# A change to a kernel

A Trainium2 kernel in Tile for eight cores. Each change is traced through the code before it is run; then its result is given, and at the end why.

## The inputs

From the reference program:

~~~python
kernel_name = 'mk_prb_d2_jaxref_r8_9c1601'
~~~

The reference program's inputs, by name, type and shape, before any split over the cores:

~~~text
L0_attn_hidden_states: bfloat16 [2, 1024, 256]
L0_attn_q_w: bfloat16 [256, 256]
L0_attn_q_b: bfloat16 [256]
L0_attn_k_w: bfloat16 [256, 256]
L0_attn_k_b: bfloat16 [256]
L0_attn_v_w: bfloat16 [256, 256]
L0_attn_v_b: bfloat16 [256]
L0_attn_o_w: bfloat16 [256, 256]
L0_attn_o_b: bfloat16 [256]
L0_ffn_W_up: bfloat16 [1024, 256]
L0_ffn_W_gate: bfloat16 [1024, 256]
L0_ffn_W_down: bfloat16 [256, 1024]
L1_attn_q_w: bfloat16 [256, 256]
L1_attn_k_w: bfloat16 [256, 256]
L1_attn_v_w: bfloat16 [256, 256]
L1_attn_q_b: bfloat16 [256]
L1_attn_k_b: bfloat16 [256]
L1_attn_v_b: bfloat16 [256]
L1_attn_out_w: bfloat16 [256, 256]
L1_attn_out_b: bfloat16 [256]
L1_ffn_SU_ug: bfloat16 [256]
L1_ffn_SU_dp: bfloat16 [1024]
L1_ffn_Wscale_ug: bfloat16 [2048]
L1_ffn_Wscale_dp: bfloat16 [256]
L1_ffn_W_up: bfloat16 [1024, 256]
L1_ffn_W_gate: bfloat16 [1024, 256]
L1_ffn_W_down: bfloat16 [256, 1024]
~~~

## The kernel

This version passes the check below. Parts that the changes do not touch are left out, as marked.

~~~python
import ml_dtypes
import numpy as np
from concourse import mybir
import concourse.bass as bass
AF = mybir.ActivationFunctionType
OP = mybir.AluOpType
AX = mybir.AxisListType
BF = mybir.dt.bfloat16
F32 = mybir.dt.float32
ALL = ("core_a", "core_b", "hbm")
GROUPS = [list(range(8))]
def input_shard_spec():
    spec = {"L0_attn_hidden_states": ("core_a", ("core_b", "hbm"), None)}
    for n in ("L0_attn_q_w", "L0_attn_k_w", "L0_attn_v_w", "L0_attn_o_w",
              "L1_attn_q_w", "L1_attn_k_w", "L1_attn_v_w", "L1_attn_out_w",
              "L0_ffn_W_up", "L0_ffn_W_gate",
              "L1_ffn_W_up", "L1_ffn_W_gate", "L1_ffn_W_down"):
        spec[n] = (ALL, None)
    spec["L0_ffn_W_down"] = (None, ALL)
    spec["L1_ffn_Wscale_dp"] = (ALL,)
    return spec
def _hadamard(n):
    h = np.ones((1, 1), np.float32)
    while h.shape[0] < n:
        h = np.block([[h, h], [h, -h]])
    return h.astype(np.float32)
def kernel(tc, ins, outs):
    nc = tc.nc
    V, S, G, PE, SP = nc.vector, nc.scalar, nc.gpsimd, nc.tensor, nc.sync
    out = outs[0]
    of = out[:, :, :].flatten_outer_dims()
    p = np.arange(128)
    h128 = _hadamard(128)
    eye = np.eye(128, dtype=np.float32)
    blk = (p[:, None] // 16 == p[None, :] // 16).astype(np.float32)
    cst_a = nc.inline_tensor(np.concatenate([eye, -eye], 1).astype(ml_dtypes.bfloat16), name="cst_a")
    sel = np.zeros((128, 2, 128), np.float32)
    for jp in range(2):
        for c in range(4):
            for d in range(16):
                sel[16 * (4 * jp + c) + d, jp, 32 * c + d] = 1.0
    cst_b = nc.inline_tensor(np.concatenate([blk, h128, -h128, sel.reshape(128, 256)], 1).astype(ml_dtypes.bfloat16), name="cst_b")
    inv = 1.0 / 10000.0 ** (np.arange(0, 16, 2, dtype=np.float32) / 16)
    ang = np.arange(1024, dtype=np.float32)[None, :] * inv[p % 8][:, None].astype(np.float32)
    sgn = np.where(p % 16 < 8, -1.0, 1.0)[:, None]
    rope = np.zeros((128, 4, 2, 256), np.float32)
    rope[:, :, 0, :] = np.cos(ang).reshape(128, 4, 256)
    rope[:, :, 1, :] = (np.sin(ang) * sgn).reshape(128, 4, 256)
    rope_d = nc.inline_tensor(rope.transpose(1, 0, 2, 3).copy(), name="rope_tab")
    ET = mybir.EngineType
    with tc.sbuf_pool(name="sb", bufs=1) as sb, \
            tc.manual_schedule(engines={ET.PE, ET.Activation, ET.DVE, ET.Pool, ET.SP}):
        def T(shape, dt, name):
            return sb.tile(shape, dt, name=name)
        def mm(o, l, r, first, last=False):
            PE.matmul(o, lhsT=l, rhs=r, start=first, stop=last, skip_group_check=True)
        def fl(ap):
            return ap.rearrange("p a b -> p (a b)")
        LQ, LK, SHIFT = 745.0, 330.0, 45.0
        gshape = {"efl": [128, 8, 6], "ekr": [128, 8, 512], "easum": [128, 8, 3], "e0": [128, 8, 8, 32], "e2u": [128, 8, 256], "e2g": [128, 8, 256],
                  "ekv": [128, 8, 34], "e2b": [128, 8, 256], "e1": [128, 12, 8, 32], "e3a": [128, 8, 512], "ek0": [128, 8, 256],
                  "ev": [128, 8, 512], "ek1": [128, 8, 256], "e3b": [128, 8, 256], "fin0": [128, 8, 256],
                  "fin1": [128, 8, 256], "fin2": [128, 8, 256]}
        gat = {n: T(sh, F32 if n in ("easum", "ekv", "efl") else BF, n) for n, sh in gshape.items()}
        cctx = tc.collective(replica_groups=GROUPS, shared_outs=[t[:] for t in gat.values()], sems=len(gat))
        cc = cctx.__enter__()
        gsem = dict(zip(gat, cc.sems))
        def bcast(n, src, pat="R p f -> S p R f", dst=None):
            dst = gat[n][:] if dst is None else dst
            cc.remote_dma_broadcast_einops(dst, src, remote_sem=gsem[n], repeat=pat)
            cc.wait_inc(gsem[n], 16, acquire=[dst])
        u0 = T([128, 3, 256], BF, "u0")
        SP.dma_start(out=u0[:, 0, :], in_=ins["L0_ffn_W_up"][:, :])
        SP.dma_start(out=u0[:, 1, :], in_=ins["L0_ffn_W_gate"][:, :])
        SP.dma_start(out=u0[:, 2, :].rearrange("p (t e) -> p t e", t=2),
                     in_=ins["L0_ffn_W_down"][:, :].rearrange("(t p) e -> p t e", p=128))
        ca = T([128, 256], BF, "ca")
        SP.dma_start(out=ca[:], in_=cst_a[:, :])
        wn0 = T([128, 256], BF, "wn0")
        x = T([128, 2, 256], BF, "x")
        SP.dma_start(out=x[:], in_=ins["L0_attn_hidden_states"][0, :, :].rearrange("(t p) d -> p t d", p=128))
        for i, n in enumerate(("q", "k", "v", "o")):
            (SP, SP, G, G)[i].dma_start(out=wn0[32 * i:32 * i + 32, :], in_=ins[f"L0_attn_{n}_w"][:, :])
        cbm = T([128, 640], BF, "cbm")
        ident, nident = ca[:, 0:128], ca[:, 128:256]
        mask, had, nhad = cbm[:, 0:128], cbm[:, 128:256], cbm[:, 256:384]
        rowb = T([128, 8, 256], BF, "rowb")
        V.memset(rowb[:], 0.0)
        rows = {}
        for i, n in enumerate(("L0_attn_k_b", "L0_attn_v_b", "L0_attn_q_b", "L0_attn_o_b", "L1_attn_k_b",
                               "L1_attn_v_b", "L1_attn_q_b", "L1_attn_out_b")):
            rows[n] = rowb[:, i, :]
        def row_dma(n):
            SP.dma_start(out=rows[n][0:1, :], in_=ins[n][:].unsqueeze(0))
        for n in ("L0_attn_k_b", "L0_attn_v_b", "L0_attn_q_b"):
            row_dma(n)
        wn1 = T([128, 256], BF, "wn1")
        for i, n in enumerate(("q", "k", "v", "out")):
            SP.dma_start(out=wn1[32 * i:32 * i + 32, :], in_=ins[f"L1_attn_{n}_w"][:, :])
        u1 = T([128, 2, 256], BF, "u1")
        brA = T([12, 128], BF, "brA")
        SP.dma_start(out=cbm[:], in_=cst_b[:, :])
        SP.dma_start(out=brA[2:4, :], in_=ins["L1_ffn_SU_ug"][:].rearrange("(t p) -> t p", t=2))
        SP.dma_start(out=brA[4:12, :], in_=ins["L1_ffn_SU_dp"][:].rearrange("(t p) -> t p", t=8))
        SP.dma_start(out=u1[:, 0, :], in_=ins["L1_ffn_W_up"][:, :])
        SP.dma_start(out=u1[:, 1, :], in_=ins["L1_ffn_W_gate"][:, :])
        for n in ("L0_attn_o_b", "L1_attn_k_b", "L1_attn_q_b", "L1_attn_v_b"):
            row_dma(n)
        pid_sp = SP.partition_id()
        cs = T([128, 2, 256], F32, "cs")
        pos = SP.snap(pid_sp % 4)
        SP.dma_start(out=cs[:].unsqueeze(0).rearrange("a p b c -> p a b c"),
                     in_=rope_d[bass.ds(pos, 1), :, :, :].rearrange("a p b c -> p a b c"))
        d1 = T([32, 1024], BF, "d1")
        SP.dma_start(out=d1[:], in_=ins["L1_ffn_W_down"][:, :])
        dsc = T([32, 1], BF, "dsc")
        SP.dma_start(out=dsc[:], in_=ins["L1_ffn_Wscale_dp"][:].unsqueeze(1))
        row_dma("L1_attn_out_b")
        wrm = T([128, 512], BF, "wrm")
        V.memset(wrm[:], 0.0)
        ones = T([128, 256], BF, "ones")
        V.memset(ones[:], 0.0)
        V.memset(ones[0:1, :], 1.0)
        rsw = T([128, 2, 256], BF, "rsw")
        V.memset(rsw[:], 0.0)
# ... lines 126 to 142 left out
        psa = tc.psum_pool(name="psa", bufs=1)
        pa = psa.__enter__()
        nps = [0]
        def PS(bank, shape, dt, name):
            nps[0] += 1
            return pa.tile(shape, dt, name=name, tag=f"p{nps[0]}", bufs=1, offset=2048 * bank)
        def warm(n, cols=512, bank=7):
            w = PS(bank, [128, 512], F32, "w")
            for _ in range(n):
                mm(w[:, 0:cols], wrm[:, 0:128], wrm[:, 0:cols], True, True)
        asum = T([128, 3], F32, "asum")
        ajunk = T([128, 3, 256], BF, "ajunk")
# ... lines 155 to 159 left out
        def ln_stat(src, tag, t):
            if t == 0:
                ln[tag] = (T([128, 2, 2], F32, f"mv{tag}"), T([128, 2], F32, f"ve{tag}"), T([128, 2], F32, f"rs{tag}"))
            mv, ve, rs = ln[tag]
            st = T([128, 6], F32, f"st{tag}{t}")
            V.bn_stats(out=st[:], in_=src[t])
            V.bn_aggr(out=mv[:, t, :], in_=st[:])
            V.tensor_scalar(ve[:, t:t + 1], mv[:, t, 1:2], 1e-5, None, OP.add)
            G.tensor_tensor(rs[:, t:t + 1], ve[:, t:t + 1], pwr[:, 0:1], OP.pow)
        def ln_apply(src, tag, mid=None):
            mv, _, rs = ln[tag]
            xn = T([128, 2, 256], BF, f"xn{tag}")
            xt = T([128, 2, 256], BF, f"xt{tag}")
            pt = [PS((3, 4)[kt], [128, 2, 128], BF, f"pt{tag}{kt}") for kt in range(2)]
            for t in range(2):
                V.tensor_scalar(xn[:, t, :], src[t], mv[:, t, 0:1], rs[:, t:t + 1], OP.subtract, OP.mult)
                for kt in range(2):
                    PE.transpose(pt[kt][:, t, :], xn[:, t, 128 * kt:128 * kt + 128], ident)
                if t == 0 and mid:
                    mid()
            S.copy(xt[:, 0, :], fl(pt[0][:]))
            V.tensor_copy(xt[:, 1, :], fl(pt[1][:]))
            return xt
        xs = [x[:, t, :] for t in range(2)]
        warm(6)
        pw0 = PS(0, [128, 2, 128], BF, "pw0")
        for kt in range(2):
            PE.transpose(pw0[:, kt, :], wn0[:, 128 * kt:128 * kt + 128], ident)
        wt0 = T([128, 256], BF, "wt0")
        S.copy(wt0[:], fl(pw0[:]))
# ... lines 190 to 193 left out
        ln_stat(xs, "0", 1)
        warm(1)
        pas = PS(1, [128, 24], F32, "pas")
        mm(pas[:], onesf[:], fl(easum[:]), True, True)
        warm(5)
        tsum = T([128, 3], F32, "tsum")
        V.tensor_reduce(tsum[:], pas[:].rearrange("p (r c) -> p c r", c=3), AX.X, OP.add)
        scl = T([128, 3], F32, "scl")
        V.tensor_scalar(scl[:], tsum[:], 1.0 / 262144.0, 1e-8, OP.mult, OP.add)
        thr = T([128, 2, 3], F32, "thr")
        V.tensor_scalar(thr[:, 0, :], scl[:], 0.5, None, OP.mult)
# ... lines 205 to 209 left out
        def quant_a(i, bank):
            V.tensor_scalar(tq[:, i, 0, :], u0[:, i, :], thr[:, 0, i:i + 1], None, OP.is_gt)
            V.tensor_scalar(tq[:, i, 1, :], u0[:, i, :], thr[:, 1, i:i + 1], None, OP.is_lt)
            pw2 = qps[i] = PS(bank, [128, 2, 128], F32, "pw2")
            for h in range(2):
                mm(pw2[:, h, :], tq[:, i, 0, 128 * h:128 * h + 128], ident, h == 0)
                mm(pw2[:, h, :], tq[:, i, 1, 128 * h:128 * h + 128], nident, False, True)
        def quant_b(i):
            S.copy(wt2[:, i, :], fl(qps[i][:]))
            if i < 2:
                bcast(("e2u", "e2g")[i], wt2[:, i, :])
# ... lines 221 to 229 left out
        def ffn0_mm(i, fp, bank):
            pf = PS(bank, [128, 2, 256], F32, "pf")
            for f in range(2):
                for kt in range(2):
                    mm(pf[:, f, :], e2[i][:, 2 * fp + f, kt, :], xt0[:, kt, :], kt == 0 and f == 0, kt == 1)
            return pf
        ups = {}
        def ffn0_up(fp, bank):
            pf = ffn0_mm(0, fp, bank)
            S.activation(th[:, fp, :], fl(pf[:]), AF.Tanh, scale=hs0)
            ups[fp] = pf
        def ffn0_ta(fp):
            V.scalar_tensor_tensor(ta[:, fp, :], th[:, fp, :], 1.0, fl(ups[fp][:]), OP.add, OP.mult)
        def ffn0_gate_a(fp, bank):
            pf = ffn0_mm(1, fp, bank)
            S.activation(gg[:, fp, :], fl(pf[:]), AF.Copy, scale=cprod[:])
        def ffn0_gate_b(fp):
            V.tensor_tensor(fl(h0[:, 2 * fp:2 * fp + 2, :]), ta[:, fp, :], gg[:, fp, :], OP.mult)
# ... lines 248 to 269 left out
        pm = mask.rearrange("p (a b) -> p a b", b=32)
# ... lines 271 to 274 left out
        G.dma_start(out=brA[0:2, :].unsqueeze(1), in_=wsc[:, bass.ds(pid_g, 1), :])
# ... lines 276 to 281 left out
        for kt in range(2):
# ... lines 283 to 302 left out
        e1v = e1[:].rearrange("p (k m) r c -> p k m (r c)", k=2)
# ... lines 304 to 344 left out
        y0 = [PS((6, 7)[t], [128, 256], F32, f"y0{t}") for t in range(2)]
# ... lines 346 to 348 left out
        def ffn0_down(fs, ts=(0, 1)):
            for f in fs:
                for t in ts:
                    mm(y0[t][:], h0[:, f, 128 * t:128 * t + 128], e2b[:, f, :], False, f == 7)
        kvt = T([128, 34], F32, "kvt")
        V.tensor_reduce(kvt[:], ekv[:, bass.ds(b4, 4), :].rearrange("p r f -> p f r"), AX.X, OP.add)
        kbd = T([128, 2, 8, 17], BF, "kbd")
        V.tensor_tensor(kbd[:], mask.rearrange("p (h e) -> p h e", h=8)[:, :, 0].unsqueeze(1).unsqueeze(3).to_broadcast([128, 2, 8, 17]),
# ... lines 357 to 362 left out
        for t in range(2):
            pn.append(PS((1, 4)[t], [128, 16, 17], F32, f"pn{t}"))
            for m in range(2):
                mm(pn[t][:, 8 * m:8 * m + 8, :], qp[:, m, 128 * t:128 * t + 128], kbd[:, m, :, :], m == 0, True)
        ffn0_gate_a(3, 3)
        for t in range(2):
            V.tensor_scalar(rz0[:, t, :], pn[t][:, :, 16], 1e-6, None, OP.add)
        ffn0_gate_b(1)
        for t in range(2):
# ... lines 372 to 377 left out
        for i in range(2):
            for kt in range(2):
                mm(pu1[:, 2 * i + kt, :], u1[:, i, 128 * kt:128 * kt + 128], du[:, i, :], i == 0 and kt == 0, True)
        ut = T([128, 4, 128], BF, "ut")
        S.copy(ut[:], pu1[:])
# ... lines 383 to 393 left out
        for t in range(2):
            ffn0_down(range(6, 8), (t,))
            for m in range(2):
                mm(y0[t][:], at0[:, m, 128 * t:128 * t + 128], e0v[:, m, 3, :], False, m == 1)
        pd1 = PS(5, [128, 8, 32], F32, "pd1")
        for t in range(8):
            mm(pd1[:, t, :], d1[:, 128 * t:128 * t + 128], dd[:], t == 0, True)
        dt_ = T([128, 256], BF, "dt_")
        S.copy(dt_[:], fl(pd1[:]))
        ph1 = PS(2, [128, 2, 2, 128], F32, "ph1")
        for k2 in range(2):
            for kt in range(2):
                mm(ph1[:, :, k2, :], nhad if (k2 == 1 and kt == 1) else had, utv[:, :, kt, :], k2 == 0 and kt == 0, kt == 1)
        wt3 = T([128, 2, 2, 128], BF, "wt3")
        for k2 in range(2):
            S.activation(wt3[:, :, k2, :], ph1[:, :, k2, :], AF.Copy, scale=su_ug[:, k2:k2 + 1])
        e3a = gat["e3a"]
        e3av = e3a[:].rearrange("p r (i k c) -> p r i k c", i=2, k=2)
        ys = [y0[t][:] for t in range(2)]
        ln_stat(ys, "1", 0)
        ln_stat(ys, "1", 1)
# ... lines 415 to 417 left out
        G.memset(vb[:, :, :, 16:17], 1.0)
        warm(2, 512, 0)
        wa = T([128, 256], F32, "wa")
        def down_first():
            warm(1, 512, 0)
            ph2 = PS(0, [128, 256], F32, "ph2")
            mm(ph2[:], had, dt_[:], True, True)
            S.copy(wa[:], ph2[:])
            proj_b(pq0, 0, "L1_attn_q_b", 0)
        x1 = T([128, 2, 256], F32, "x1")
        def half(pp, j):
            return pp[j][:] if isinstance(pp, list) else pp[:, j, :]
        def proj_b(pp, mi, n, m):
            bs = (rows[n], rsw[:, 1 - mi, :])
            for j in range(2):
                mm(half(pp, j), bs[j][:, 128 * m:128 * m + 128], ones[:, :], j == 0 or isinstance(pp, list))
        def proj(pp, mi, m):
            for j, mm_ in enumerate((mi, mi + 4)):
                for kt in range(2):
                    mm(half(pp, j), e1v[:, kt, mm_, 128 * m:128 * m + 128], xt1[:, kt, :], False, kt == 1)
        pk0 = [PS((5, 1)[j], [128, 256], F32, f"pk0{j}") for j in range(2)]
        pq0 = PS(2, [128, 2, 256], F32, "pq0")
        proj_b(pk0, 1, "L1_attn_k_b", 0)
        xt1 = ln_apply(ys, "1", down_first)
        kT = T([128, 2, 256], BF, "kT")
        qT = T([128, 2, 256], BF, "qT")
        ek = [gat["ek0"], gat["ek1"]]
        ev = gat["ev"]
        def rope_a(pp):
            ra = sb.tile([128, 2, 256], F32, name="ra", tag="ra", bufs=2)
            V.tensor_tensor(ra[:], pp[:], cs[:], OP.mult)
            return ra
        def ropes(dst, pp, m):
            ra = sb.tile([128, 2, 256], F32, name="ra", tag="ra", bufs=2)
            if isinstance(pp, list):
                for j in range(2):
                    V.tensor_tensor(ra[:, j, :], pp[j][:], cs[:, j, :], OP.mult)
            else:
                V.tensor_tensor(ra[:], pp[:], cs[:], OP.mult)
            V.tensor_tensor(dst[:, m, :], ra[:, 0, :], ra[:, 1, :], OP.add)
        sq = T([128, 2, 2, 256], BF, "sq")
        kg = T([128, 2, 256], BF, "kg")
        def norms(m, i, bank):
            n2 = PS(bank, [128, 256], F32, "n2")
            mm(n2[:], mask, sq[:, m, i, :], True, True)
            return n2
        def kgate(m, bank):
            n2 = norms(m, 0, bank)
            V.scalar_tensor_tensor(kg[:, m, :], n2[:], LK, kT[:, m, :], OP.is_le, OP.mult)
            return n2
        qm = T([128, 2, 2, 2, 128], BF, "qm")
        plim = T([128, 2], F32, "plim")
        for e in range(2):
            G.tensor_scalar(plim[:, e:e + 1], par[:, e:e + 1], LQ + 1.0, -1.0, OP.mult, OP.add)
        def qsquare(m):
            V.tensor_tensor(sq[:, m, 1, :], qT[:, m, :], qT[:, m, :], OP.mult)
        def qmask(m, n2):
            for e in range(2):
                V.scalar_tensor_tensor(qm[:, m, :, e, :], n2[:].rearrange("p (t c) -> p t c", t=2), plim[:, e:e + 1],
                                       qT[:, m, :].rearrange("p (t c) -> p t c", t=2), OP.is_le, OP.mult)
        proj(pk0, 1, 0)
        ropes(kT, pk0, 0)
        S.activation(sq[:, 0, 0, :], pk0[0][:], AF.Square)
        proj(pq0, 0, 0)
        S.activation(sq[:, 0, 1, :], pq0[:, 0, :], AF.Square)
        kgate(0, 3)
        bcast("ek0", kg[:, 0, :])
        pv = PS(1, [128, 2, 256], F32, "pv")
        for t in range(2):
            mm(pv[:, t, :], ones[:, 0:128], rows["L1_attn_v_b"], t == 0)
            for kt in range(2):
                mm(pv[:, t, :], xt1[:, kt, 128 * t:128 * t + 128], e1v[:, kt, 2, :], False, kt == 1)
        vn = T([128, 2, 256], BF, "vn")
        n2q = norms(0, 1, 4)
        S.copy(vn[:], pv[:])
        for t in range(2):
            S.copy(x1[:, t, :], y0[t][:])
        bcast("ev", fl(vn[:]))
        wt4 = T([128, 8, 32], BF, "wt4")
        def down_second():
            wb = T([128, 256], F32, "wb")
            src, dst = wa, wb
            for g in (1, 2, 4):
                sv = src[:].rearrange("p (a b c) -> p a b c", b=2, c=32 * g)
                dv = dst[:].rearrange("p (a b c) -> p a b c", b=2, c=32 * g)
                G.tensor_tensor(dv[:, :, 0, :], sv[:, :, 0, :], sv[:, :, 1, :], OP.add)
                G.tensor_tensor(dv[:, :, 1, :], sv[:, :, 0, :], sv[:, :, 1, :], OP.subtract)
                src, dst = dst, src
            G.tensor_tensor(wt4[:], src[:].rearrange("p (t c) -> p t c", t=8),
                            su_dp.unsqueeze(2).to_broadcast([128, 8, 32]), OP.mult)
# ... lines 508 to 513 left out
        rk1 = rope_a(pk1)
        h1 = T([128, 8, 256], BF, "h1")
        th1 = T([128, 8, 256], BF, "th1")
        gt1 = T([128, 8, 256], BF, "gt1")
        pgs = {}
        def ffn1_gate(h, bank):
            pf = PS(bank, [128, 2, 256], F32, "pg")
            for f in range(2):
                for kt in range(2):
                    mm(pf[:, f, :], e3av[:, 2 * h + f, 1, kt, :], xt1[:, kt, :], kt == 0 and f == 0, kt == 1)
            S.activation(fl(th1[:, 2 * h:2 * h + 2, :]), fl(pf[:]), AF.Tanh, scale=0.5)
            pgs[h] = pf
        def ffn1_silu(h):
            V.scalar_tensor_tensor(fl(gt1[:, 2 * h:2 * h + 2, :]), fl(th1[:, 2 * h:2 * h + 2, :]), 1.0, fl(pgs[h][:]), OP.add, OP.mult)
        kb = [(T([128, 1, 2, 128], BF, f"kba{m}"), T([128, 3, 2, 128], BF, f"kbb{m}")) for m in range(2)]
        def kcopy(m):
            V.tensor_copy(kb[m][0][:].rearrange("p r t c -> p r (t c)"), ek[m][:, bass.ds(b4, 1), :])
            V.tensor_copy(kb[m][1][:].rearrange("p r t c -> p r (t c)"), ek[m][:, bass.ds(b41, 3), :])
        def vcopy():
            for t in range(2):
                V.tensor_copy(vb[:].rearrange("p (r t) h c -> p r t h c", t=2)[:, :, t, :, 0:16],
                              ev[:, bass.ds(b4, 4), 256 * t:256 * t + 256].rearrange("p r (h c) -> p r h c", h=16))
        for g in (1, 2, 3, 0):
            ffn1_gate(g, 4 + g)
        kcopy(0)
        for g in (1, 2, 3, 0):
            ffn1_silu(g)
        y1 = None
        pus = [None] * 4
        def ffn1_up(f):
            h = f // 2
            if f % 2 == 0:
                pus[h] = PS(7, [128, 2, 256], F32, "pu")
            for kt in range(2):
                mm(pus[h][:, f % 2, :], e3av[:, f, 0, kt, :], xt1[:, kt, :], kt == 0 and f % 2 == 0, kt == 1)
            if f % 2 == 1:
                V.tensor_tensor(h1[:, 2 * h:2 * h + 2, :], gt1[:, 2 * h:2 * h + 2, :], pus[h][:], OP.mult)
        e3b = gat["e3b"]
        e3bv = e3b[:].rearrange("p r (t c) -> p r t c", t=8)
        def ffn1_down(i):
            nonlocal y1
            if i == 0:
                y1 = PS(6, [128, 2, 256], F32, "y1")
                for t in range(2):
                    mm(y1[:, t, :], ones[:, 0:128], rows["L1_attn_out_b"], t == 0)
                return
            f = i - 1
            for t in range(2):
                mm(y1[:, t, :], h1[:, f, 128 * t:128 * t + 128], e3bv[:, :, f, :], False)
        pq1 = [None]
        def q1(j):
            if j == 0:
                pq1[0] = PS(5, [128, 2, 256], F32, "pq1")
            bs = (rows["L1_attn_q_b"], rsw[:, 1, :])
            mm(pq1[0][:, j, :], bs[j][:, 128:256], ones[:, :], j == 0)
            for kt in range(2):
                mm(pq1[0][:, j, :], e1v[:, kt, 4 * j, 128:256], xt1[:, kt, :], False, kt == 1)
            if j == 1:
                ropes(qT, pq1[0], 1)
                qsquare(1)
        gat_e = gat["efl"]
        flg = T([128, 1], mybir.dt.int32, "flg")
        safe = T([128, 1], F32, "safe")
        mx = T([128, 6], F32, "mx")
        fmx = T([128, 4], F32, "fmx")
        limt = T([128, 2, 2], F32, "limt")
        G.memset(limt[:, :, 0], LK)
        G.memset(limt[:, :, 1], LQ)
        bad = T([128, 5], BF, "bad")
        G.memset(bad[:], 0.0)
        kbar = T([128, 2], F32, "kbar")
        kbm = T([128, 2, 8], BF, "kbm")
        mn = T([8, 1], F32, "mn")
        cnt = T([128, 1], F32, "cnt")
        ats = T([128, 2, 256], BF, "ats")
        G.memset(ats[:], 0.0)
        all1 = T([128, 128], BF, "all1")
        G.memset(all1[:], 1.0)
        hm = T([128, 8], F32, "hm")
        G.tensor_copy(hm[:], mask.rearrange("p (h e) -> p h e", h=8)[:, :, 0])
        def peak():
            n2 = PS(6, [128, 2, 256], F32, "n2p")
            mm(fl(n2[:]), mask, fl(sq[:, 0, :, :]), True, True)
            V.tensor_reduce(mx[:, 0:2], n2[:], AX.X, OP.max)
        def spread():
            V.tensor_reduce(mx[:, 4:6], kT[:], AX.X, OP.add)
            bcast("efl", mx[:])
            bcast("ekr", fl(kT[:]))
        def flags_a():
            V.tensor_reduce(fmx[:], gat_e[:, :, 0:4].rearrange("p r c -> p c r"), AX.X, OP.max)
            V.tensor_tensor(bad[:, 0:4], fmx[:], fl(limt[:]), OP.is_gt)
            V.tensor_reduce(kbar[:], gat_e[:, bass.ds(b4, 4), 4:6].rearrange("p r c -> p c r"), AX.X, OP.add)
            V.tensor_tensor(kbm[:], hm[:].unsqueeze(1).to_broadcast([128, 2, 8]),
                            kbar[:].unsqueeze(2).to_broadcast([128, 2, 8]), OP.mult)
        def flags_b():
            pm = PS(6, [8, 2, 256], F32, "pm")
            for m in range(2):
                mm(pm[:, m, :], kbm[:, m, :], qT[:, m, :], m == 0, True)
            V.tensor_reduce(mn[:], fl(pm[:]), AX.X, OP.min)
            V.tensor_scalar(bad[0:8, 4:5], mn[:], (SHIFT - 79.0) * 4.0 * 1024.0, None, OP.is_lt)
        def flags_c():
            pb = PS(7, [128, 5], F32, "pb")
            mm(pb[:], all1[:], bad[:], True, True)
            V.tensor_reduce(cnt[:], pb[:], AX.X, OP.add)
            V.tensor_scalar(safe[:], cnt[:], 0.5, None, OP.is_lt)
            V.tensor_scalar(flg[:], cnt[:], 0.5, None, OP.is_gt)
        reg = None
        def exact_flag():
            nonlocal reg
            reg = nc.values_load(flg[0:1, 0:1], min_val=0, max_val=1,
                                 skip_runtime_bounds_check_because="a flag, 0 or 1")
        def exact():
            with tc.If(reg > 0):
                kbu = T([128, 2, 1024], BF, "kbu")
                ekr = gat["ekr"][:].rearrange("p r (m c) -> p r m c", m=2)
                for m in range(2):
                    V.tensor_copy(kbu[:, m, :].rearrange("p (r c) -> p r c", r=4), ekr[:, bass.ds(b4, 4), m, :])
                oall = T([128, 32, 16], BF, "oall")
                with tc.For_i(0, 32) as i:
                    exact_head(kbu, oall, i)
                pt = PS(7, [128, 2, 256], BF, "ptx")
                for b in range(4):
                    PE.transpose(pt[:, b // 2, 128 * (b % 2):128 * (b % 2) + 128], fl(oall[:, 8 * b:8 * b + 8, :]), ident)
                V.tensor_copy(ats[:], pt[:])
        def exact_head(kbu, oall, i):
            h, mt, m = i % 8, i // 8, i // 16
            qh = sb.tile([128, 128], BF, name="qh", tag="qh")
            V.tensor_scalar(qh[:], fl(qT[:])[:, bass.ds(mt * 128, 128)], hm[:, bass.ds(h, 1)], None, OP.mult)
            ps = PS(0, [128, 1024], F32, "sx")
            for j in range(2):
                mm(ps[:, 512 * j:512 * j + 512], qh[:], kbu[:, bass.ds(m, 1), 512 * j:512 * j + 512].rearrange("p a c -> p (a c)"), True, True)
            nm = sb.tile([128, 2], F32, name="nm", tag="nm")
            V.tensor_reduce(nm[:, 0:1], ps[:], AX.X, OP.max)
            V.tensor_scalar(nm[:, 1:2], nm[:, 0:1], -0.25, None, OP.mult)
            px = sb.tile([128, 1024], BF, name="px", tag="px")
            S.activation(px[:], ps[:], AF.Exp, scale=0.25, bias=nm[:, 1:2])
            pt = PS(2, [128, 8, 128], BF, "ptp")
            for b in range(8):
                PE.transpose(pt[:, b, :], px[:, 128 * b:128 * b + 128], ident)
            pts = sb.tile([128, 8, 128], BF, name="pts", tag="pts")
            V.tensor_copy(pts[:], pt[:])
            o = PS(3, [128, 32], F32, "ox")
            for b in range(8):
                mm(o[:], pts[:, b, :], vb[:, b, bass.ds(h + m * 8, 1), :].rearrange("p a c -> p (a c)"), b == 0, b == 7)
            rz = sb.tile([128, 1], F32, name="rzx", tag="rzx")
            V.reciprocal(rz[:], o[:, 16:17])
            V.tensor_scalar(oall[:, bass.ds(i, 1), :], o[:, 0:16].unsqueeze(1), rz[:], None, OP.mult)
        tiles = ((0, 128), (128, 64), (192, 64))
        chunks = [(ti, m, jp, kc) for ti in range(3) for m in range(2) for jp in range(2) for kc in range((4, 2, 2)[ti])]
        prs = [None] * 32
        po, ost = {}, {}
        onek = T([128, 32], BF, "onek")
        G.memset(onek[:], 1.0)
        wop = T([128, 4, 256], BF, "wop")
        selv = cbm[:, 384:640].rearrange("p (j c) -> p j c", j=2)
        def scores(ci):
            ti, m, jp, kc = chunks[ci]
            q0, qw = tiles[ti]
            nk = 256 // qw
            s = PS(2 * (ci % 2), [128, 2, nk, 2 * qw], F32, "s")
            for kk in range(nk):
                b = kc * nk + kk
                for j in range(2):
                    r0 = 32 * (2 * jp + j)
                    mm(s[:, j, kk, :], kb[m][min(b // 2, 1)][r0:r0 + 32, max(b // 2 - 1, 0), b % 2, :],
                       qm[r0:r0 + 32, m, q0 // 128, :, q0 % 128:q0 % 128 + qw], kk == 0, True)
            prs[ci] = sb.tile([128, 2, nk, 2, qw], BF, name="pr", tag="pr", bufs=7)
            S.activation(prs[ci][:].rearrange("p a b c d -> p (a b c d)"),
                         s[:].rearrange("p a b c -> p (a b c)"), AF.Exp, scale=0.25, bias=-SHIFT)
        def values(ci):
            ti, m, jp, kc = chunks[ci]
            qw = tiles[ti][1]
            nk = 256 // qw
            if ti < 2:
                if jp == 0 and kc == 0:
                    po[ti, m] = PS(4 + m, [128, 2, qw], F32, "po")
                o, z = po[ti, m][:, jp, :], None
            else:
                if kc == 0 and (m == 1 or jp == 0):
                    po[ti, m, jp] = PS((4, 4, 5, 7)[2 * m + jp], [128, 2, 2 - m, qw], F32, "po2")
                t = po[ti, m, 0 if m == 0 else jp]
                o, z = t[:, 0, jp * (1 - m), :], t[:, 1, jp * (1 - m), :]
            fresh = ti < 2 and kc == 0 and jp == 0
            if ti == 2 and kc == 0 and (jp == 0 or m == 1):
                n = 2 * (2 - m) * qw
                mm(t[:].rearrange("p a b c -> p (a b c)"), ones[:, 0:128], tiny[:, 0:n], True)
            for kk in range(nk):
                b = kc * nk + kk
                last = b == 7
                for j in range(2):
                    for e in range(2):
                        c = 2 * j + e
                        mm(o[32 * c:32 * c + 32, :], vb[:, b, 8 * m + 4 * jp + c, :], prs[ci][:, j, kk, e, :],
                           fresh and kk == 0, last)
                if z is not None:
                    for j in range(2):
                        for e in range(2):
                            c = 2 * j + e
                            mm(z[32 * c:32 * c + 32, :], onek[:], prs[ci][:, j, kk, e, :], False, last)
        def norm_a(ti, m):
            o = T([128, 2, tiles[ti][1]], BF, f"oT{ti}{m}")
            V.tensor_copy(o[:], po[ti, m][:])
            ost[ti, m] = o
        def norm_b(ti, m):
            qw = tiles[ti][1]
            pt = PS(4 + m, [qw, 2, 4, 32], BF, "pto")
            for g in range(2):
                PE.transpose(pt[:, g, :, :].rearrange("p a b -> p (a b)"), ost[ti, m][:, g, :], ident)
            rz = T([qw, 2, 4], F32, f"rz{ti}{m}")
            V.tensor_scalar(rz[:], pt[:, :, :, 16], 1e-36, None, OP.max)
            V.reciprocal(rz[:], rz[:])
            on = T([qw, 2, 4, 16], BF, f"on{ti}{m}")
            V.scalar_tensor_tensor(on[:], pt[:, :, :, 0:16], safe[0:qw, :], rz[:].unsqueeze(3).to_broadcast([qw, 2, 4, 16]),
                                   OP.mult, OP.mult)
            ost[ti, m] = on
        def norm_c(ti, m):
            qw = tiles[ti][1]
            pt = PS(4 + m, [128, qw], BF, "ptc")
            PE.transpose(pt[:], ost[ti, m][:].rearrange("p a b c -> p (a b c)"), ident[0:qw, 0:qw])
            ot = T([128, qw], BF, f"ot{ti}{m}")
            V.tensor_tensor(ot[:], pt[:], ats[:, m, tiles[ti][0]:tiles[ti][0] + qw], OP.add)
            ost[ti, m] = ot
        def yrows(ti):
            q0, qw = tiles[ti]
            return slice(q0 % 128, q0 % 128 + qw), q0 // 128
        def mm_exact(ti, m):
            r, t = yrows(ti)
            q0, qw = tiles[ti]
            mm(y1[r, t, :], ats[:, m, q0:q0 + qw], e1v[:, m, 3, :], False)
        def norm_d(ti, m):
            r, t = yrows(ti)
            mm(y1[r, t, :], ost[ti, m][:], e1v[:, m, 3, :], False, m == 1)
        def norm_z(m, jps):
            t = po[2, m, 0 if m == 0 else jps[0]]
            n = len(jps)
            rz = T([128, n, 64], F32, f"rzz{m}{jps[0]}")
            V.reciprocal(rz[:], t[:, 1, :, :])
            at = T([128, n, 64], BF, f"at{m}{jps[0]}")
            V.scalar_tensor_tensor(at[:], t[:, 0, :, :], safe[:], rz[:], OP.mult, OP.mult)
            ost[2, m, jps[0]] = at
        def norm_y(m, jps):
            r, t = yrows(2)
            for i, jp in enumerate(jps):
                mm(y1[r, t, :], ost[2, m, jps[0]][:, i, :], wop[:, 2 * m + jp, :], False, m == 1 and jp == 1)
        def out_weights(m):
            pw = PS(7, [128, 2, 256], F32, "pwo")
            for jp in range(2):
                mm(pw[:, jp, :], selv[:, jp, :], e1v[:, m, 3, :], jp == 0, True)
            V.tensor_copy(wop[:, 2 * m:2 * m + 2, :], pw[:])
        def store(ti):
            r, t = yrows(ti)
            qw = tiles[ti][1]
            res = T([128, 256], BF, f"res{ti}")
            V.tensor_tensor(res[r, :], y1[r, t, :], x1[r, t, :], OP.add)
            f = gat[f"fin{ti}"]
            bcast(f"fin{ti}", res[r, :], dst=f[r, :, :])
            SP.dma_start(out=of.rearrange("(r t p) d -> t p r d", t=256 // qw, p=qw)[tiles[ti][0] // qw], in_=f[r, :, :])
        side = {i: [] for i in range(34)}
        def kadd():
            V.tensor_tensor(kT[:, 1, :], rk1[:, 0, :], rk1[:, 1, :], OP.add)
            V.tensor_tensor(sq[:, 1, 0, :], kT[:, 1, :], kT[:, 1, :], OP.mult)
        side[1].append(kadd)
        n2k = []
        def k1():
            n2k.append(kgate(1, 6))
            bcast("ek1", kg[:, 1, :])
            bcast("e3b", fl(wt4[:]))
        def q1m():
            n2 = norms(1, 1, 5)
            qmask(1, n2)
            V.tensor_reduce(mx[:, 2:3], n2k[0][:], AX.X, OP.max)
            kcopy(1)
            n2k.append(n2)
        side[1].append(lambda: q1(0))
        side[3].append(k1)
        side[5].append(q1m)
        side[2].append(lambda: q1(1))
        for f in range(8):
            side[(7, 9, 11, 15)[f // 2]].append(lambda f=f: ffn1_up(f))
        for i in range(9):
            side[(17, 19, 19, 21, 21, 23, 23, 25, 25)[i]].append(lambda i=i: ffn1_down(i))
        for c0, ti, m in ((10, 0, 0), (18, 0, 1), (22, 1, 0), (26, 1, 1)):
            for d, fn in ((0, norm_a), (6 if c0 == 10 else 1, norm_b), (7 if c0 == 10 else 3 - ti, norm_c)):
                side[c0 + d].append(lambda fn=fn, ti=ti, m=m: fn(ti, m))
        side[7].append(peak)
        side[8].append(lambda: V.tensor_reduce(mx[:, 3:4], n2k[1][:], AX.X, OP.max))
        side[8].append(spread)
        side[12].append(flags_a)
        side[13].append(flags_b)
        side[15].insert(0, flags_c)
        side[23].append(lambda: out_weights(0))
        side[27] += [lambda: mm_exact(2, 0), lambda: mm_exact(2, 1)]
        side[27].append(lambda: out_weights(1))
        side[16].append(exact_flag)
        side[17].insert(0, exact)
        side[25] += [lambda: norm_d(0, 0), lambda: norm_d(0, 1), lambda: store(0)]
        side[29] += [lambda: norm_d(1, 0), lambda: norm_d(1, 1), lambda: store(1)]
        side[30].append(lambda: norm_z(0, (0, 1)))
        done = 0
        for ci in range(32):
            scores(ci)
            if ci == 1:
                vcopy()
            if (ci % 2 == 0 and ci >= 4) or ci == 31:
                while done < (31 if ci == 31 else ci - 1):
                    values(done)
                    if done == 29:
                        norm_z(1, (0,))
                    done += 1
            if ci in (5, 14, 15, 16, 17, 19, 21, 25):
                warm(1, 512 if 15 <= ci <= 21 else 256, 6 if ci < 15 and ci != 5 else 7)
            elif ci in (0, 2, 3):
                warm((2, 0, 1, 1)[ci], 384, (3, 6, 6, 6)[ci])
            for fn in side[ci]:
                fn()
        values(31)
        norm_y(0, (0, 1))
        norm_y(1, (0,))
        norm_z(1, (1,))
        norm_y(1, (1,))
        store(2)
        psa.__exit__(None, None, None)
        cctx.__exit__(None, None, None)
~~~

## The check

Each version is built for the chip and then run in the instruction-level simulator with its race detector on. The run must end, and the outputs must be finite and agree with the reference within bounds. A version can fail by a data race, a semaphore race, a deadlock, NaN or inf, wrong values, a read of memory that it has not written, or a refusal by the build. The simulator fills memory that was never written with NaN and refuses most reads of bytes that still belong to an earlier tile. Tile gives a tile its slot at its first write; tiles of one tag take their slots in the order in which the code first writes them, while other ready work may be reordered; a deadlock over slots is found when the kernel is built.

## Change 1, to the kernel above

~~~diff
--- before.py
+++ after.py
@@ -34,12 +34,7 @@
     eye = np.eye(128, dtype=np.float32)
     blk = (p[:, None] // 16 == p[None, :] // 16).astype(np.float32)
     cst_a = nc.inline_tensor(np.concatenate([eye, -eye], 1).astype(ml_dtypes.bfloat16), name="cst_a")
-    sel = np.zeros((128, 2, 128), np.float32)
-    for jp in range(2):
-        for c in range(4):
-            for d in range(16):
-                sel[16 * (4 * jp + c) + d, jp, 32 * c + d] = 1.0
-    cst_b = nc.inline_tensor(np.concatenate([blk, h128, -h128, sel.reshape(128, 256)], 1).astype(ml_dtypes.bfloat16), name="cst_b")
+    cst_b = nc.inline_tensor(np.concatenate([blk, h128, -h128], 1).astype(ml_dtypes.bfloat16), name="cst_b")
     inv = 1.0 / 10000.0 ** (np.arange(0, 16, 2, dtype=np.float32) / 16)
     ang = np.arange(1024, dtype=np.float32)[None, :] * inv[p % 8][:, None].astype(np.float32)
     sgn = np.where(p % 16 < 8, -1.0, 1.0)[:, None]
@@ -81,7 +76,7 @@
         SP.dma_start(out=x[:], in_=ins["L0_attn_hidden_states"][0, :, :].rearrange("(t p) d -> p t d", p=128))
         for i, n in enumerate(("q", "k", "v", "o")):
             (SP, SP, G, G)[i].dma_start(out=wn0[32 * i:32 * i + 32, :], in_=ins[f"L0_attn_{n}_w"][:, :])
-        cbm = T([128, 640], BF, "cbm")
+        cbm = T([128, 384], BF, "cbm")
         ident, nident = ca[:, 0:128], ca[:, 128:256]
         mask, had, nhad = cbm[:, 0:128], cbm[:, 128:256], cbm[:, 256:384]
         rowb = T([128, 8, 256], BF, "rowb")
@@ -475,6 +470,8 @@
             for e in range(2):
                 V.scalar_tensor_tensor(qm[:, m, :, e, :], n2[:].rearrange("p (t c) -> p t c", t=2), plim[:, e:e + 1],
                                        qT[:, m, :].rearrange("p (t c) -> p t c", t=2), OP.is_le, OP.mult)
+        for t in range(2):
+            mm(y0[t][:], ones[:, 0:128], rows["L1_attn_out_b"], False)
         proj(pk0, 1, 0)
         ropes(kT, pk0, 0)
         S.activation(sq[:, 0, 0, :], pk0[0][:], AF.Square)
@@ -540,13 +537,13 @@
             ffn1_silu(g)
         y1 = None
         pus = [None] * 4
-        def ffn1_up(f):
+        def ffn1_up(u):
+            f, kt = u // 2, u % 2
             h = f // 2
-            if f % 2 == 0:
-                pus[h] = PS(7, [128, 2, 256], F32, "pu")
-            for kt in range(2):
-                mm(pus[h][:, f % 2, :], e3av[:, f, 0, kt, :], xt1[:, kt, :], kt == 0 and f % 2 == 0, kt == 1)
-            if f % 2 == 1:
+            if u % 4 == 0:
+                pus[h] = PS((7, 6)[h % 2], [128, 2, 256], F32, "pu")
+            mm(pus[h][:, f % 2, :], e3av[:, f, 0, kt, :], xt1[:, kt, :], u % 4 == 0, kt == 1)
+            if u % 4 == 3:
                 V.tensor_tensor(h1[:, 2 * h:2 * h + 2, :], gt1[:, 2 * h:2 * h + 2, :], pus[h][:], OP.mult)
         e3b = gat["e3b"]
         e3bv = e3b[:].rearrange("p r (t c) -> p r t c", t=8)
@@ -554,12 +551,8 @@
             nonlocal y1
             if i == 0:
                 y1 = PS(6, [128, 2, 256], F32, "y1")
-                for t in range(2):
-                    mm(y1[:, t, :], ones[:, 0:128], rows["L1_attn_out_b"], t == 0)
-                return
-            f = i - 1
-            for t in range(2):
-                mm(y1[:, t, :], h1[:, f, 128 * t:128 * t + 128], e3bv[:, :, f, :], False)
+            t, f = i // 8, i % 8
+            mm(y1[:, t, :], h1[:, f, 128 * t:128 * t + 128], e3bv[:, :, f, :], i == 0)
         pq1 = [None]
         def q1(j):
             if j == 0:
@@ -585,8 +578,13 @@
         kbm = T([128, 2, 8], BF, "kbm")
         mn = T([8, 1], F32, "mn")
         cnt = T([128, 1], F32, "cnt")
-        ats = T([128, 2, 256], BF, "ats")
-        G.memset(ats[:], 0.0)
+        wop = T([128, 4, 256], BF, "wop")
+        G.memset(wop[:], 0.0)
+        wopv = wop[:].rearrange("p (m j) e -> p m j e", m=2)
+        for jp in range(2):
+            for c in range(4):
+                h16 = 16 * (4 * jp + c)
+                SP.dma_start(out=wopv[32 * c:32 * c + 16, :, jp, :], in_=e1v[h16:h16 + 16, :, 3, :])
         all1 = T([128, 128], BF, "all1")
         G.memset(all1[:], 1.0)
         hm = T([128, 8], F32, "hm")
@@ -594,7 +592,7 @@
         def peak():
             n2 = PS(6, [128, 2, 256], F32, "n2p")
             mm(fl(n2[:]), mask, fl(sq[:, 0, :, :]), True, True)
-            V.tensor_reduce(mx[:, 0:2], n2[:], AX.X, OP.max)
+            n2k.append(n2)
         def spread():
             V.tensor_reduce(mx[:, 4:6], kT[:], AX.X, OP.add)
             bcast("efl", mx[:])
@@ -606,13 +604,13 @@
             V.tensor_tensor(kbm[:], hm[:].unsqueeze(1).to_broadcast([128, 2, 8]),
                             kbar[:].unsqueeze(2).to_broadcast([128, 2, 8]), OP.mult)
         def flags_b():
-            pm = PS(6, [8, 2, 256], F32, "pm")
+            pm = PS(4, [8, 2, 256], F32, "pm")
             for m in range(2):
                 mm(pm[:, m, :], kbm[:, m, :], qT[:, m, :], m == 0, True)
             V.tensor_reduce(mn[:], fl(pm[:]), AX.X, OP.min)
             V.tensor_scalar(bad[0:8, 4:5], mn[:], (SHIFT - 79.0) * 4.0 * 1024.0, None, OP.is_lt)
         def flags_c():
-            pb = PS(7, [128, 5], F32, "pb")
+            pb = PS(4, [128, 5], F32, "pb")
             mm(pb[:], all1[:], bad[:], True, True)
             V.tensor_reduce(cnt[:], pb[:], AX.X, OP.add)
             V.tensor_scalar(safe[:], cnt[:], 0.5, None, OP.is_lt)
@@ -634,7 +632,11 @@
                 pt = PS(7, [128, 2, 256], BF, "ptx")
                 for b in range(4):
                     PE.transpose(pt[:, b // 2, 128 * (b % 2):128 * (b % 2) + 128], fl(oall[:, 8 * b:8 * b + 8, :]), ident)
+                ats = T([128, 2, 256], BF, "ats")
                 V.tensor_copy(ats[:], pt[:])
+                for t in range(2):
+                    for m in range(2):
+                        mm(y1[:, t, :], ats[:, m, 128 * t:128 * t + 128], e1v[:, m, 3, :], False)
         def exact_head(kbu, oall, i):
             h, mt, m = i % 8, i // 8, i // 16
             qh = sb.tile([128, 128], BF, name="qh", tag="qh")
@@ -664,8 +666,6 @@
         po, ost = {}, {}
         onek = T([128, 32], BF, "onek")
         G.memset(onek[:], 1.0)
-        wop = T([128, 4, 256], BF, "wop")
-        selv = cbm[:, 384:640].rearrange("p (j c) -> p j c", j=2)
         def scores(ci):
             ti, m, jp, kc = chunks[ci]
             q0, qw = tiles[ti]
@@ -731,15 +731,11 @@
             pt = PS(4 + m, [128, qw], BF, "ptc")
             PE.transpose(pt[:], ost[ti, m][:].rearrange("p a b c -> p (a b c)"), ident[0:qw, 0:qw])
             ot = T([128, qw], BF, f"ot{ti}{m}")
-            V.tensor_tensor(ot[:], pt[:], ats[:, m, tiles[ti][0]:tiles[ti][0] + qw], OP.add)
+            V.tensor_copy(ot[:], pt[:])
             ost[ti, m] = ot
         def yrows(ti):
             q0, qw = tiles[ti]
             return slice(q0 % 128, q0 % 128 + qw), q0 // 128
-        def mm_exact(ti, m):
-            r, t = yrows(ti)
-            q0, qw = tiles[ti]
-            mm(y1[r, t, :], ats[:, m, q0:q0 + qw], e1v[:, m, 3, :], False)
         def norm_d(ti, m):
             r, t = yrows(ti)
             mm(y1[r, t, :], ost[ti, m][:], e1v[:, m, 3, :], False, m == 1)
@@ -755,11 +751,6 @@
             r, t = yrows(2)
             for i, jp in enumerate(jps):
                 mm(y1[r, t, :], ost[2, m, jps[0]][:, i, :], wop[:, 2 * m + jp, :], False, m == 1 and jp == 1)
-        def out_weights(m):
-            pw = PS(7, [128, 2, 256], F32, "pwo")
-            for jp in range(2):
-                mm(pw[:, jp, :], selv[:, jp, :], e1v[:, m, 3, :], jp == 0, True)
-            V.tensor_copy(wop[:, 2 * m:2 * m + 2, :], pw[:])
         def store(ti):
             r, t = yrows(ti)
             qw = tiles[ti][1]
@@ -775,37 +766,34 @@
         side[1].append(kadd)
         n2k = []
         def k1():
-            n2k.append(kgate(1, 6))
+            n2k.append(kgate(1, 7))
             bcast("ek1", kg[:, 1, :])
             bcast("e3b", fl(wt4[:]))
         def q1m():
             n2 = norms(1, 1, 5)
             qmask(1, n2)
-            V.tensor_reduce(mx[:, 2:3], n2k[0][:], AX.X, OP.max)
+            V.tensor_reduce(mx[:, 2:3], n2k[1][:], AX.X, OP.max)
             kcopy(1)
-            n2k.append(n2)
+            V.tensor_reduce(mx[:, 0:2], n2k[0][:], AX.X, OP.max)
+            V.tensor_reduce(mx[:, 3:4], n2[:], AX.X, OP.max)
+            spread()
         side[1].append(lambda: q1(0))
         side[3].append(k1)
         side[5].append(q1m)
         side[2].append(lambda: q1(1))
-        for f in range(8):
-            side[(7, 9, 11, 15)[f // 2]].append(lambda f=f: ffn1_up(f))
-        for i in range(9):
-            side[(17, 19, 19, 21, 21, 23, 23, 25, 25)[i]].append(lambda i=i: ffn1_down(i))
+        for u in range(16):
+            side[(7, 7, 7, 9, 9, 9, 11, 11, 11, 13, 13, 15, 15, 15, 17, 17)[u]].append(lambda u=u: ffn1_up(u))
+        for i in range(16):
+            side[(19, 19, 19, 21, 21, 21, 23, 23, 23, 25, 25, 27, 27, 27, 29, 29)[i]].append(lambda i=i: ffn1_down(i))
         for c0, ti, m in ((10, 0, 0), (18, 0, 1), (22, 1, 0), (26, 1, 1)):
             for d, fn in ((0, norm_a), (6 if c0 == 10 else 1, norm_b), (7 if c0 == 10 else 3 - ti, norm_c)):
                 side[c0 + d].append(lambda fn=fn, ti=ti, m=m: fn(ti, m))
-        side[7].append(peak)
-        side[8].append(lambda: V.tensor_reduce(mx[:, 3:4], n2k[1][:], AX.X, OP.max))
-        side[8].append(spread)
-        side[12].append(flags_a)
-        side[13].append(flags_b)
+        side[3].insert(0, peak)
+        side[11].append(flags_a)
+        side[13].insert(0, flags_b)
         side[15].insert(0, flags_c)
-        side[23].append(lambda: out_weights(0))
-        side[27] += [lambda: mm_exact(2, 0), lambda: mm_exact(2, 1)]
-        side[27].append(lambda: out_weights(1))
         side[16].append(exact_flag)
-        side[17].insert(0, exact)
+        side[21].insert(0, exact)
         side[25] += [lambda: norm_d(0, 0), lambda: norm_d(0, 1), lambda: store(0)]
         side[29] += [lambda: norm_d(1, 0), lambda: norm_d(1, 1), lambda: store(1)]
         side[30].append(lambda: norm_z(0, (0, 1)))
@@ -820,10 +808,8 @@
                     if done == 29:
                         norm_z(1, (0,))
                     done += 1
-            if ci in (5, 14, 15, 16, 17, 19, 21, 25):
-                warm(1, 512 if 15 <= ci <= 21 else 256, 6 if ci < 15 and ci != 5 else 7)
-            elif ci in (0, 2, 3):
-                warm((2, 0, 1, 1)[ci], 384, (3, 6, 6, 6)[ci])
+            if ci in (0, 2, 5):
+                warm((2, 0, 1, 1, 1, 1)[ci], (384, 384, 384, 0, 0, 256)[ci], (3, 6, 6, 6, 6, 5)[ci])
             for fn in side[ci]:
                 fn()
         values(31)
~~~

### Trace

1. The hunks, in order.
 - `sel` goes and `cst_b` narrows from 640 to 384 columns.
 - `cbm` becomes [128, 384].
 - Two new matmuls add `rows["L1_attn_out_b"]` into `y0[t]` (banks 6, 7) before `proj(pk0, 1, 0)`.
 - `ffn1_up(u)` becomes one matmul per unit, with `pus[h]` in bank 7 or 6.
 - `ffn1_down(i)` becomes one matmul per unit, 16 in all, without the bias matmuls; `y1` stays in bank 6.
 - `ats` at top level goes; `wop` is zeroed on Pool and filled by eight SP DMAs out of `e1v`.
 - `peak` keeps its tile in `n2k`; `pm` and `pb` move to bank 4.
 - `exact` allocates `ats` and adds into `y1` inside the `If`.
 - `selv`, `mm_exact`, `out_weights` go; `norm_c` copies.
 - `k1` uses bank 7; `q1m` does all the reduces and `spread`. The `side` table and the `warm` calls change.

2. `cbm`. `blk`, `h128`, `-h128` make 3·128 = 384 columns, equal to the tile. The printed users are `mask`, `had`, `nhad`, ending at 384; the only use beyond that, `selv`, is removed along with `out_weights`. Closed.

3. Bias into `y0`. Does the addition reach the layer norm? `ln_stat(ys, ...)` and `xt1 = ln_apply(ys, "1", down_first)` read `y0` in earlier code, so the PE write is a write after read on a tracked tile. The later reader is `S.copy(x1[:, t, :], y0[t][:])`. Is the flag `False` right? `y0` was accumulated by matmuls with `False`, the last being the `e0v` pair, over all 256 columns, and so the bits of those columns are set. A clear would need a matmul with `first_mm` or a bf16 transpose in bank 6 or 7 meanwhile. The printed ones there are in banks 0 (`warm(2, 512, 0)`, `ph2`), 5, 1, 2, 3, 4. The matmul adds. `ones` has row 0 equal to one and the other rows zero, and `rowb` was zeroed, so exactly the bias is added. `store` adds `x1` to `y1`, so the bias enters once, as the removed `y1` bias did.

4. `ffn1_up`. The slots are u 0,1,2 at 7; 3,4,5 at 9; 6,7,8 at 11; 9,10 at 13; 11,12,13 at 15; 14,15 at 17. First trips: u=0 allocates bank 7, f=0, kt=0, start; u=1 kt=1 adds; u=2 is f=1, kt=0 without start onto cleared bits, which overwrites; u=3 adds, then the DVE multiply. u=4 takes bank 6 at 9; u=7 reads it at 11. u=8 takes bank 7 at 11, after the u=3 read at 9. u=12 takes bank 6 at 15, after the read at 11; u=15 multiplies at 17. Does anything start a group in bank 7 or 6 between? The `warm` calls now run only at ci 0 (bank 3), 2 (bank 6) and 5 (bank 5); `pb` and `pm` left 7 and 6. Nothing does.

5. `ffn1_down`. i 0–2 at 19, 3–5 at 21, 6–8 at 23, 9–10 at 25, 11–13 at 27, 14–15 at 29. `y1` takes bank 6 at 19, after the multiply on `pus[3]` at 17. i=0 has t=0, f=0 and start; it clears the bits of the whole 2 KiB bank, as the Trainium skill's PSUM page gives the zero region. i=8 has t=1, f=0, no start: overwrite if the bits are clear. t=0 is complete at 23 (i=7), and `store(0)` is at 25. t=1 is complete at 29, where i=14, 15 were appended before `norm_d(1, ·)` and `store(1)`. Last rows: `norm_y` after the loop.
 Could PE write t=1 in bank 6 while DVE reads t=0 in `store(0)`? That is one tensor, `y1`, and same-bank pairs of two engines within a tensor are serialized. Closed.

6. The matmuls in `exact`, at 21 by `insert(0)`. Is `y1` begun? Yes, at 19. If taken, t=0 adds to the partial sum; t=1 overwrites at m=0, sets bits, adds at m=1; i=8 later adds. If not taken, i=8 overwrites. Both are right. `ats` is written in full by `V.tensor_copy(ats[:], pt[:])` in the same block and read nowhere outside. With `safe` zero the fast terms vanish, as before. Banks 0–3 and 7 used in the block: scores(20) and scores(21) are consumed by their Exp; bank 7 last held `pus[2]`, read at 15. `po2` takes 7 only at `values(30)`.

7. `wop`. `e1v[h16:h16+16, :, 3, :]` is [16, 2, 256]; `wopv[32*c:32*c+16, :, jp, :]` is [16, 2, 256]. First trip jp=0, c=0: rows 0–15 to rows 0–15. Middle jp=1, c=0: rows 64–79 to rows 0–15 of slots 1 and 3. Last jp=1, c=3: rows 112–127 to rows 96–111. The old `sel` sent row 16(4jp+c)+d to 32c+d, slot 2m+jp: the same map. Both are bf16, so HWDGE need not cast. Later dims step inside a partition, as the DMA page requires. Rows 32c+16 and up stay zero from `G.memset(wop[:], 0.0)`, which precedes the DMAs on overlapping bytes, a tracked write after write.
 Is `e1` there when SP reads? `bcast` attaches `acquire=[dst]` to the wait, and SP already reads acquired buffers this way in `store`. The broadcast of `e1` is among lines left out; `proj` reads the same buffer earlier. Could the SP wait close a cycle? SP waits on a Pool memset and on `e1`; Pool's preceding work needs nothing SP issues after these DMAs. The eight DMAs write disjoint bytes, and `norm_y` reads after them. Closed.

8. `peak`, `k1`, `q1m`. `side[3]` is [peak, k1], so `n2k[0]` is the pair for m=0 and `n2k[1]` the k norm of m=1. `q1m` at 5 writes mx 2, then 0:2, then 3; `spread` writes 4:6 and only then broadcasts all six. The pairs match `limt` (LK, LQ per m). Banks: `peak` in 6 is read at 5, before `pus[1]` at 9; `k1` in 7 is read at 5, before `pus[0]` at 7. `norms(1, 1, 5)` follows `warm` in bank 5 on PE, and `pq1` was read at 2; `po[0, 1]` comes at values(8), ci 10. `kT[:, 1, :]` and `sq[:, 1, 0, :]` come from `kadd` at 1, `qT` and `sq` m=1 from `q1(1)` at 2. `peak`'s `sq[:, 0]` was written before the loop.

9. Bank 4 for the flags. `po[0, 0]` holds chunks 0–7; `norm_a(0, 0)` reads it at 10, after values(7). `pm` at 13 and `pb` at 15 follow, then `norm_b(0, 0)` at 16, `norm_c` at 17, and `po[1, 0]` at values(16), ci 18. `flags_a` at 11 precedes `flags_b` at 13 and `flags_c` at 15; `flg` is loaded at 16, before 21. `safe` is written at 15, before `norm_b` at 16. Closed.

10. `efl` and `ekr` are sent earlier, with the order ek1, e3b, efl, ekr unchanged and one semaphore each, so no wait can be met by another's increments. The `warm` tuples: ci 0 gives 2/384/bank 3, ci 2 gives 1/384/bank 6, ci 5 gives 1/256/bank 5. Indices are in range. At ci 2, bank 6 last held the `pg` tile, read by `ffn1_silu`. `norm_c` as a PSUM bf16 read into SBUF is legal.

11. Weighing. No certain fault was met. The riskiest new access is the SP read of `e1` into `wop`, closed by the acquired gather and the matching index map; next is the conditional write of `y1[:, 1, :]`, closed by the start at i=0 clearing the bank. The forecast is a pass, with some doubt left for the lines not shown.

Verdict before the run: it passes the check (chance of passing: 82 in 100).

### Result

The version passed the check.

## Why change 1 passed

A near version deadlocked:

~~~text
concourse.bass_interp.DeadlockException: Deadlock detected!
Tile w_788 (needed by I-789, InstMatmult from kernel.py::51) is waiting for a slot of tag 'p66' of pool 'psa' (bufs=1); live tiles on the bytes of that tag's free slots: n2p_740.
If tiles on the same bytes must be live at the same time, give one of them other bytes, for example with offset= or a larger ring window.
Core 0, ins I-791, InstMatmult from kernel.py::51 deadlocked waiting for instruction I-789, InstMatmult from kernel.py::51 to start in instruction I-791
Core 0, ins I-792, InstTensorScalarPtr from kernel.py::471 deadlocked waiting for instruction I-791, InstMatmult from kernel.py::51 to complete in instruction I-792
[cut]
~~~

From that version to this one:

~~~diff
--- before.py
+++ after.py
@@ -810,5 +810,5 @@
                     done += 1
             if ci in (0, 2, 5):
-                warm((2, 0, 1, 1, 1, 1)[ci], (384, 384, 384, 0, 0, 256)[ci], (3, 6, 6, 6, 6, 6)[ci])
+                warm((2, 0, 1, 1, 1, 1)[ci], (384, 384, 384, 0, 0, 256)[ci], (3, 6, 6, 6, 6, 5)[ci])
             for fn in side[ci]:
                 fn()
~~~

The tightest place is bank 6 around trip 5. `peak` now runs first in `side[3]` and only keeps its tile: `n2k.append(n2)`. That tile's one reader, `V.tensor_reduce(mx[:, 0:2], n2k[0][:], AX.X, OP.max)`, stands in `q1m`, in `side[5]`. The loop calls `warm` before `side[ci]`, so at trip 5 the `n2p` tile is still live when `warm` wants a bank. The last tuple gives bank 5 there. Its previous tile, `pq1`, was read by `ropes` at trip 2, so the slot is free, and `norms(1, 1, 5)` follows on the same PE.

The near version had 6 in that place. Its message says `w_788` waits for a slot whose bytes `n2p_740` holds. I-789 is that warm matmul. I-791, a matmul, waits for I-789 to start, and I-792, an `InstTensorScalarPtr`, waits for I-791. These are likely the matmul of `norms(1, 1, 5)` and the first op of `qmask`. The reduce that frees `n2p` comes after `qmask` on DVE, which closes the cycle.

The deciding rule comes from message and code: a tile gets its bytes only when the live tile's last use, here a read, can run first, and PE and DVE here keep code order. The old kernel warmed at trip 5 in bank 7, whose last tile had been read, while the norm tile of `k1` was still live in bank 6; it placed `n2p` only at trip 7 and read it inside `peak`.

On a chip. No chip run of this version is shown, and a pass in the simulator leaves that open.

The trace in hindsight. The forecast was right. Step 8 decided it: `peak` in 6 is read at 5, and "`norms(1, 1, 5)` follows `warm` in bank 5 on PE, and `pq1` was read at 2". Step 10 reads the tuple as 1/256/bank 5. Neither step sets the live `n2p` against the warm call that runs before `side[5]`, and step 11 ranks other accesses as riskiest, so the narrow point was recorded but not weighed. Step 7 rested on left-out lines for the broadcast of `e1` and for Pool's earlier work; the pass settles that doubt in the simulator only.

To carry over. When a read of a PSUM tile is moved to a later trip, list every tile placed in that bank between the write and the new read, warm-up matmuls included. Check whether the loop body issues them before the reader on an in-order engine.
